# A change to a kernel

A Trainium2 kernel in raw Bass. Each change is traced through the code before it is run; then its result is given, and at the end why.

## The inputs

From the reference program:

~~~python
kernel_name = 'mk_adj_preln_d1_adj_r2_c4dc38'
_drawn_inputs = setup_inputs
def setup_inputs(seed: int=0):
    np.random.seed(seed)
    _w = jnp.asarray
    def _rec_inputs():
        import jax
        import jax.numpy as jnp
        _gk = jax.random.key(seed)
        x = 7.22e-05 + 1 * jax.random.normal(jax.random.fold_in(_gk, 1), (64, 128, 128), jnp.float32)
        _w = (1.0 + jnp.arange(128, dtype=jnp.float32)) ** (-0.5)
        _w = _w / _w.mean()
        _pij = jnp.clip(0.0625 * _w[:, None] * _w[None, :], 0.0, 1.0)
        _a = jax.random.uniform(jax.random.fold_in(_gk, 2), (64, 128, 128)) < _pij
        _af = _a.astype(jnp.float32)
        adj = _af
        _nm = jnp.ones((64, 128), dtype=bool)
        nodemask = jnp.where(_nm, 1.0, 0.0).astype(jnp.float32)
        return (x, adj, nodemask)
    x, adj, nodemask = _rec_inputs()
    def _L0_gnn_setup():
        import jax, jax.numpy as jnp
        import numpy as np
        B, N, D, C, L = (64, 256, 128, 128, 5)
        EDGE_P = 0.02
        def _gru_cell(m, h, w_ih, w_hh, b_ih, b_hh):
            gi = m @ w_ih.T + b_ih
            gh = h @ w_hh.T + b_hh
            i_r, i_z, i_n = jnp.split(gi, 3, axis=-1)
            h_r, h_z, h_n = jnp.split(gh, 3, axis=-1)
            r = jax.nn.sigmoid(i_r + h_r)
            z = jax.nn.sigmoid(i_z + h_z)
            n = jnp.tanh(i_n + r * h_n)
            return (1.0 - z) * n + z * h
        key = jax.random.key(seed)
        ks = jax.random.split(key, 8)
        x = jax.random.normal(ks[0], (B, N, D), dtype=jnp.float32)
        adj = (jax.random.uniform(ks[1], (B, N, N)) < EDGE_P).astype(jnp.float32)
        mask = jnp.ones((B, N), dtype=jnp.float32)
        s = 1.0 / np.sqrt(C).astype(np.float32)
        weight = jax.random.uniform(ks[2], (L, C, C), minval=-s, maxval=s, dtype=jnp.float32)
        w_ih = jax.random.uniform(ks[3], (3 * C, C), minval=-s, maxval=s, dtype=jnp.float32)
        w_hh = jax.random.uniform(ks[4], (3 * C, C), minval=-s, maxval=s, dtype=jnp.float32)
        b_ih = jax.random.uniform(ks[5], (3 * C,), minval=-s, maxval=s, dtype=jnp.float32)
        b_hh = jax.random.uniform(ks[6], (3 * C,), minval=-s, maxval=s, dtype=jnp.float32)
        return dict(x=x, adj=adj, mask=mask, weight=weight, w_ih=w_ih, w_hh=w_hh, b_ih=b_ih, b_hh=b_hh)
    _L0_gnn_all = _L0_gnn_setup()
    _L0_gnn_in = {k: v for k, v in _L0_gnn_all.items() if k in ('weight', 'w_ih', 'w_hh', 'b_ih', 'b_hh')}
    del _L0_gnn_all
    return {'x': x, 'adj': adj, 'nodemask': nodemask, 'L0_gnn_weight': _L0_gnn_in['weight'], 'L0_gnn_w_ih': _L0_gnn_in['w_ih'], 'L0_gnn_w_hh': _L0_gnn_in['w_hh'], 'L0_gnn_b_ih': _L0_gnn_in['b_ih'], 'L0_gnn_b_hh': _L0_gnn_in['b_hh']}
def setup_inputs(seed=0):
    import zlib
    import numpy as np
    out = dict(_drawn_inputs(seed))
    spreads = {}
    factors = {}
    for name, (base, spread) in spreads.items():
        noise = np.random.default_rng([zlib.crc32(name.encode()), seed]).standard_normal(out[name].shape)
        drawn = base * np.exp(spread * noise) if base else spread * noise
        out[name] = jnp.asarray(drawn.astype(out[name].dtype))
    for name, factor in factors.items():
        out[name] = (out[name] * factor).astype(out[name].dtype)
    return out
~~~

## The kernel

This version passes the check below.

~~~python
from contextlib import ExitStack
import concourse.bass as bass
from concourse import mybir
ALU = mybir.AluOpType
ACT = mybir.ActivationFunctionType
AX = mybir.AxisListType
F32 = mybir.dt.float32
F16 = mybir.dt.float16
I32 = mybir.dt.int32
P = 128
TG = 4
TILE = TG * P
GATES = 3
CG = GATES * P
EPS = 1e-05
GROUP = 4
RING = 2 * GROUP
EXPONENT = 0x7F800000
TOP = 2.0 ** 14
def gnn_kernel(nc, x, adj, maskT, fold_lhs, w_ihT, w_hhT, bias_ih, bias_hh, ident, out):
    B = x.shape[0]
    L = fold_lhs.shape[1]
    TILES = B // TG
    LAST = L - 1
    units = [(g * GROUP + s, l) for g in range(TILES // GROUP) for l in range(L) for s in range(GROUP)]
    N = len(units)
    at = {u: K for K, u in enumerate(units)}
    inner = [sum(l < LAST for _, l in units[:K + 1]) for K in range(N)]
    outer = [sum(l == LAST for _, l in units[:K + 1]) for K in range(N)]
    x_t = x.rearrange("(t g) n d -> t n g d", g=TG)
    adj_t = adj.rearrange("(t g) i j -> t i g j", g=TG)
    out_t = out.rearrange("(t g) n d -> t n g d", g=TG)
    with ExitStack() as ctx:
        def sb(name, shape, dt=F32):
            return ctx.enter_context(nc.sbuf_tensor(name, shape, dt))
        def bank(name):
            return ctx.enter_context(nc.psum_tensor(name, [P, TILE], F32))
        def sem(name):
            return ctx.enter_context(nc.semaphore(name))
        x_all = sb("x_all", [P, TILES, TILE])
        adj_in = sb("adj_in", [P, GROUP, TILE])
        mask_sb = sb("mask_sb", [P, B])
        ident_sb = sb("ident_sb", [P, P])
        ones = sb("ones", [P, P])
        fold_in = sb("fold_in", [P, L * P])
        wih_sb = sb("wih_sb", [P, CG])
        whh_sb = sb("whh_sb", [P, CG])
        table_warm = sb("table_warm", [P, 1])
        u_hi = sb("u_hi", [P, CG], F16)
        u_lo = sb("u_lo", [P, CG], F16)
        v_hi = sb("v_hi", [P, L, CG], F16)
        v_lo = sb("v_lo", [P, L, CG], F16)
        b_ih = sb("b_ih", [P, GATES])
        b_hh = sb("b_hh", [P, GATES])
        b_sum = sb("b_sum", [P, GATES])
        b_hn = sb("b_hn", [P, 1])
        w_max = sb("w_max", [P, 3])
        w_bound = sb("w_bound", [P, 2])
        top = sb("top", [P, 1])
        power = sb("power", [P, 1], I32)
        unscale = sb("unscale", [P, 1])
        scale = sb("scale", [P, 1])
        bn = sb("bn", [P, TG, 6])
        mean_var = sb("mean_var", [P, 2, TG, 2])
        var_eps = sb("var_eps", [P, 2, TG])
        eps = sb("eps", [P, TG])
        neg_half = sb("neg_half", [P, TG])
        rstd = sb("rstd", [P, 2, TG])
        h0 = sb("h0", [P, GROUP, TILE])
        a = sb("a", [P, RING, TILE], F16)
        h = sb("h", [P, RING, TILE])
        hp = sb("hp", [P, RING, 2 * TILE], F16)
        nat = ctx.enter_context(nc.sbuf_tensor("nat", [P, RING, 2 * TG, P], F16))
        s_hi = sb("s_hi", [P, 2, TILE], F16)
        s_lo = sb("s_lo", [P, 2, TILE], F16)
        r = sb("r", [P, TILE])
        z = sb("z", [P, 2, TILE])
        rhn = sb("rhn", [P, TILE])
        n = sb("n", [P, 2, TILE])
        diff = sb("diff", [P, 2, TILE])
        zdiff = sb("zdiff", [P, 2, TILE])
        ps_r, ps_z, ps_hn, ps_in = bank("ps_r"), bank("ps_z"), bank("ps_hn"), bank("ps_in")
        ps_s, ps_t, ps_f, ps_v = bank("ps_s"), bank("ps_t"), bank("ps_f"), bank("ps_v")
        x_loaded = [sem(f"x_loaded{i}") for i in range(RING)]
        adj_loaded = [sem(f"adj_loaded{i}") for i in range(GROUP)]
        nat_loaded = [sem(f"nat_loaded{i}") for i in range(RING)]
        stored = sem("stored")
        whh_loaded, wih_loaded, fold_loaded = sem("whh_loaded"), sem("wih_loaded"), sem("fold_loaded")
        bias_loaded, mask_loaded, ident_loaded = sem("bias_loaded"), sem("mask_loaded"), sem("ident_loaded")
        consts_set, w_max_done, bound_mm, top_done = sem("consts_set"), sem("w_max_done"), sem("bound_mm"), sem("top_done")
        w_bound_done, power_done, unscale_done, scale_done = sem("w_bound_done"), sem("power_done"), sem("unscale_done"), sem("scale_done")
        bias_done, u_hi_done, u_lo_done = sem("bias_done"), sem("u_hi_done"), sem("u_lo_done")
        v_mm, v_hi_done, v_lo_done = sem("v_mm"), sem("v_hi_done"), sem("v_lo_done")
        bn_done, aggr_done, var_done, rstd_done = sem("bn_done"), sem("aggr_done"), sem("var_done"), sem("rstd_done")
        h0_done, a_done, t_mm = sem("h0_done"), sem("a_done"), sem("t_mm")
        nat_hi_init, nat_lo_init = sem("nat_hi_init"), sem("nat_lo_init")
        h_hi_init, h_lo_init = sem("h_hi_init"), sem("h_lo_init")
        s_mm, r_mm, z_mm, in_mm, f_mm = sem("s_mm"), sem("r_mm"), sem("z_mm"), sem("in_mm"), sem("f_mm")
        s_hi_done, s_lo_done = sem("s_hi_done"), sem("s_lo_done")
        r_done, z_done, n_done = sem("r_done"), sem("z_done"), sem("n_done")
        rhn_done, npre_done, h_done = sem("rhn_done"), sem("npre_done"), sem("h_done")
        diff_done, zdiff_done, out_done = sem("diff_done"), sem("zdiff_done"), sem("out_done")
        h_hi_done, h_lo_done = sem("h_hi_done"), sem("h_lo_done")
        def block_of(tile_ap, q):
            return tile_ap[:, q * P:(q + 1) * P]
        def h_hi(t):
            return hp[:, t % RING, 0:TILE]
        def h_lo(t):
            return hp[:, t % RING, TILE:2 * TILE]
        def nat_hi(t):
            return nat[:, t % RING, 0:TG].rearrange("p g c -> p (g c)")
        def nat_lo(t):
            return nat[:, t % RING, TG:2 * TG].rearrange("p g c -> p (g c)")
        def prepared_at(K):
            g, l, j = K // (L * GROUP), K // GROUP % L, K % GROUP
            i = l - 1 if g == 0 else l
            t = (g + 1) * GROUP + i
            return (t, j) if 0 <= i < GROUP and t < TILES else (None, j)
        block = ctx.enter_context(nc.Block())
        @block.sync
        def _(sp):
            def load_x(t):
                sp.dma_start(x_all[:, t].rearrange("p (g d) -> p g d", g=TG), x_t[t]).then_inc(x_loaded[t % RING], 16)
            def load_adj(t):
                if t >= GROUP:
                    sp.wait_ge(a_done, t - GROUP + 1)
                sp.dma_start(adj_in[:, t % GROUP].rearrange("p (g d) -> p g d", g=TG), adj_t[t]).then_inc(
                    adj_loaded[t % GROUP], 16)
            def transpose(K):
                t = units[K][0]
                sp.wait_ge(h_lo_done, inner[K])
                sp.dma_start_transpose(nat[:, t % RING], hp[:, t % RING]).then_inc(nat_loaded[t % RING], 16)
            def store(K):
                t = units[K][0]
                sp.wait_ge(out_done, outer[K])
                sp.dma_start(out_t[t], x_all[:, t].rearrange("p (g d) -> p g d", g=TG)).then_inc(stored, 16)
            for t in range(GROUP):
                load_x(t)
                load_adj(t)
            for t in range(GROUP, 2 * GROUP):
                load_x(t)
                load_adj(t)
            for K in range(1, N + 3):
                if K - 1 < N and units[K - 1][1] < LAST:
                    transpose(K - 1)
                if K < N:
                    t, j = prepared_at(K)
                    if t is not None and j == 3 and t + GROUP < TILES:
                        sp.wait_ge(x_loaded[(t + GROUP) % RING], 16 * ((t + GROUP) // RING))
                        load_x(t + GROUP)
                        load_adj(t + GROUP)
                if K >= 3 and units[K - 3][1] == LAST:
                    store(K - 3)
            sp.wait_ge(stored, 16 * TILES)
        @block.tensor
        def _(pe):
            def three(ps, w_hi, w_lo, m_hi, m_lo, start, stop):
                nc.tensor.matmul(ps[:], w_hi, m_hi, start=start, stop=False)
                nc.tensor.matmul(ps[:], w_hi, m_lo, start=False, stop=False)
                return nc.tensor.matmul(ps[:], w_lo, m_hi, start=False, stop=stop)
            def h_product(K, k, ps):
                t = units[K][0]
                three(ps, block_of(u_hi, k), block_of(u_lo, k), h_hi(t), h_lo(t), True, k == 2)
            def h_products(K):
                t, l = units[K]
                if l == 0:
                    pe.wait_ge(h_lo_init, t + 1)
                else:
                    pe.wait_ge(h_lo_done, inner[at[t, l - 1]])
                if K:
                    pe.wait_ge(r_done, K)
                h_product(K, 0, ps_r)
                if K:
                    pe.wait_ge(z_done, K)
                h_product(K, 1, ps_z)
                if K:
                    pe.wait_ge(rhn_done, K)
                h_product(K, 2, ps_hn)
            def s_product(K, k, ps):
                t, l = units[K]
                return three(ps, block_of(v_hi[:, l], k), block_of(v_lo[:, l], k),
                             s_hi[:, K % 2], s_lo[:, K % 2], k == 2, True)
            def aggregate(K):
                t, l = units[K]
                if l == 0:
                    pe.wait_ge(nat_lo_init, t + 1)
                    pe.wait_ge(a_done, t + 1)
                else:
                    pe.wait_ge(nat_loaded[t % RING], 16 * (t // RING * LAST + l))
                if K:
                    pe.wait_ge(s_lo_done, K)
                for q in range(TG):
                    a_q = block_of(a[:, t % RING], q)
                    nc.tensor.matmul(block_of(ps_s, q), block_of(nat_hi(t), q), a_q, start=True, stop=False)
                    last = nc.tensor.matmul(block_of(ps_s, q), block_of(nat_lo(t), q), a_q, start=False, stop=True)
                last.then_inc(s_mm, 1)
            def transpose_first(t):
                pe.wait_ge(h0_done, t + 1)
                if t:
                    pe.wait_ge(h_hi_init, t)
                for q in range(TG):
                    last = nc.tensor.transpose(block_of(ps_t, q), block_of(h0[:, t % GROUP], q), ident_sb[:])
                last.then_inc(t_mm, 1)
            def transpose_last(K):
                t = units[K][0]
                pe.wait_ge(h_done, K + 1)
                if outer[K] > 1:
                    pe.wait_ge(out_done, outer[K] - 1)
                for q in range(TG):
                    last = nc.tensor.transpose(block_of(ps_f, q), block_of(h[:, t % RING], q), ident_sb[:])
                last.then_inc(f_mm, 1)
            def fold(l):
                if l:
                    pe.wait_ge(v_lo_done, l)
                nc.tensor.matmul(ps_v[:, 0:CG], block_of(fold_in, l), wih_sb[:], start=True, stop=True).then_inc(v_mm, 1)
            def first():
                pe.wait_ge(consts_set, 3)
                pe.wait_ge(w_bound_done, 1)
                nc.tensor.matmul(ps_f[:, 0:2], ones[:], w_bound[:], start=True, stop=True).then_inc(bound_mm, 1)
                fold(0)
                pe.wait_ge(ident_loaded, 16)
                transpose_first(0)
                aggregate(0)
                pe.wait_ge(u_lo_done, 1)
            first()
            for K in range(N):
                h_products(K)
                pe.wait_ge(s_lo_done, K + 1)
                if K % GROUP == 0 and K < L * GROUP:
                    pe.wait_ge(v_lo_done, units[K][1] + 1)
                s_product(K, 0, ps_r).then_inc(r_mm, 1)
                s_product(K, 1, ps_z).then_inc(z_mm, 1)
                if K < GROUP - 1:
                    transpose_first(K + 1)
                if K >= 2 and units[K - 2][1] == LAST:
                    transpose_last(K - 2)
                if K + 1 < N:
                    aggregate(K + 1)
                if K:
                    pe.wait_ge(n_done, K)
                s_product(K, 2, ps_in).then_inc(in_mm, 1)
                if K < LAST:
                    fold(K + 1)
                t, j = prepared_at(K)
                if t is not None and j == 3:
                    transpose_first(t)
            transpose_last(N - 2)
            transpose_last(N - 1)
        @block.scalar
        def _(act):
            def natural_high(t):
                act.wait_ge(h0_done, t + 1)
                nc.scalar.activation(nat_hi(t), h0[:, t % GROUP], ACT.Relu).then_inc(nat_hi_init, 1)
            def transposed_high(t):
                act.wait_ge(t_mm, t + 1)
                nc.scalar.activation(h[:, t % RING], ps_t[:], ACT.Relu)
                nc.scalar.activation(h_hi(t), ps_t[:], ACT.Relu).then_inc(h_hi_init, 1)
            def s_high(K):
                act.wait_ge(s_mm, K + 1)
                nc.scalar.copy(s_hi[:, K % 2], ps_s[:]).then_inc(s_hi_done, 1)
            def gate_r(K):
                act.wait_ge(r_mm, K + 1)
                if K:
                    act.wait_ge(rhn_done, K)
                nc.scalar.activation(r[:], ps_r[:], ACT.Sigmoid, bias=b_sum[:, 0:1], scale=unscale[:, 0:1]).then_inc(r_done, 1)
            def gate_z(K):
                act.wait_ge(z_mm, K + 1)
                if K >= 2:
                    act.wait_ge(zdiff_done, K - 1)
                nc.scalar.activation(z[:, K % 2], ps_z[:], ACT.Sigmoid, bias=b_sum[:, 1:2], scale=unscale[:, 0:1]).then_inc(z_done, 1)
            def gate_n(K):
                act.wait_ge(npre_done, K + 1)
                if K >= 2:
                    act.wait_ge(h_done, K - 1)
                nc.scalar.activation(n[:, K % 2], ps_in[:], ACT.Tanh, bias=b_ih[:, 2:3], scale=unscale[:, 0:1]).then_inc(n_done, 1)
            def state_high(K):
                act.wait_ge(h_done, K + 1)
                t = units[K][0]
                nc.scalar.copy(h_hi(t), h[:, t % RING]).then_inc(h_hi_done, 1)
            def v_high(l):
                act.wait_ge(v_mm, l + 1)
                nc.scalar.activation(v_hi[:, l], ps_v[:, 0:CG], ACT.Copy, scale=scale[:, 0:1]).then_inc(v_hi_done, 1)
            def first():
                act.dma_start(whh_sb[:], w_hhT).then_inc(whh_loaded, 16)
                act.dma_start(wih_sb[:], w_ihT).then_inc(wih_loaded, 16)
                act.dma_start(fold_in[:].rearrange("p (l d) -> p l d", l=L), fold_lhs).then_inc(fold_loaded, 16)
                act.wait_ge(consts_set, 2)
                nc.scalar.activation(table_warm[:], eps[:, 0:1], ACT.Sigmoid)
                natural_high(0)
                transposed_high(0)
                act.wait_ge(whh_loaded, 16)
                act.wait_ge(scale_done, 1)
                nc.scalar.activation(u_hi[:], whh_sb[:], ACT.Copy, scale=scale[:, 0:1]).then_inc(u_hi_done, 1)
                v_high(0)
                s_high(0)
                natural_high(1)
                act.wait_ge(bias_done, 2)
            first()
            for K in range(N):
                gate_r(K)
                gate_z(K)
                if K < GROUP - 1:
                    transposed_high(K + 1)
                if K + 1 < N:
                    s_high(K + 1)
                if K < GROUP - 2:
                    natural_high(K + 2)
                if K < LAST:
                    v_high(K + 1)
                gate_n(K)
                t, j = prepared_at(K)
                if t is not None and j == 2:
                    natural_high(t)
                if t is not None and j == 3:
                    transposed_high(t)
                if K and units[K - 1][1] < LAST:
                    state_high(K - 1)
        @block.vector
        def _(dve):
            def moments(t):
                dve.wait_ge(x_loaded[t % RING], 16 * (t // RING + 1))
                if t:
                    dve.wait_ge(aggr_done, t)
                for q in range(TG):
                    last = nc.vector.bn_stats(bn[:, q], block_of(x_all[:, t], q))
                last.then_inc(bn_done, 1)
            def aggregate(t):
                dve.wait_ge(bn_done, t + 1)
                if t >= 2:
                    dve.wait_ge(h0_done, t - 1)
                for q in range(TG):
                    last = nc.vector.bn_aggr(mean_var[:, t % 2, q], bn[:, q])
                last.then_inc(aggr_done, 1)
            def natural_low(t):
                dve.wait_ge(nat_hi_init, t + 1)
                nc.vector.scalar_tensor_tensor(out=nat_lo(t), in0=h0[:, t % GROUP], scalar=0.0, in1=nat_hi(t),
                                               op0=ALU.max, op1=ALU.subtract).then_inc(nat_lo_init, 1)
            def transposed_low(t):
                dve.wait_ge(h_hi_init, t + 1)
                nc.vector.tensor_tensor(h_lo(t), h[:, t % RING], h_hi(t), ALU.subtract).then_inc(h_lo_init, 1)
            def s_low(K):
                dve.wait_ge(s_hi_done, K + 1)
                nc.vector.tensor_tensor(s_lo[:, K % 2], ps_s[:], s_hi[:, K % 2], ALU.subtract).then_inc(s_lo_done, 1)
            def r_times_hn(K):
                dve.wait_ge(r_done, K + 1)
                nc.vector.scalar_tensor_tensor(out=rhn[:], in0=ps_hn[:], scalar=b_hn[:, 0:1], in1=r[:],
                                               op0=ALU.add, op1=ALU.mult).then_inc(rhn_done, 1)
            def n_input(K):
                dve.wait_ge(in_mm, K + 1)
                dve.wait_ge(rhn_done, K + 1)
                nc.vector.tensor_tensor(ps_in[:], ps_in[:], rhn[:], ALU.add).then_inc(npre_done, 1)
            def new_state(K):
                t = units[K][0]
                dve.wait_ge(zdiff_done, K + 1)
                nc.vector.tensor_tensor(h[:, t % RING], n[:, K % 2], zdiff[:, K % 2], ALU.add).then_inc(h_done, 1)
            def state_low(K):
                t = units[K][0]
                dve.wait_ge(h_hi_done, inner[K])
                nc.vector.tensor_tensor(h_lo(t), h[:, t % RING], h_hi(t), ALU.subtract).then_inc(h_lo_done, 1)
            def final(K):
                t = units[K][0]
                if outer[K] == 1:
                    dve.wait_ge(mask_loaded, 16)
                dve.wait_ge(f_mm, outer[K])
                for q in range(TG):
                    x_q = block_of(x_all[:, t], q)
                    last = nc.vector.scalar_tensor_tensor(
                        out=x_q, in0=block_of(ps_f, q), scalar=mask_sb[:, t * TG + q:t * TG + q + 1],
                        in1=x_q, op0=ALU.mult, op1=ALU.add)
                last.then_inc(out_done, 1)
            def v_low(l):
                dve.wait_ge(v_hi_done, l + 1)
                nc.vector.scalar_tensor_tensor(out=v_lo[:, l], in0=ps_v[:, 0:CG], scalar=scale[:, 0:1], in1=v_hi[:, l],
                                               op0=ALU.mult, op1=ALU.subtract).then_inc(v_lo_done, 1)
            def weight_scale():
                dve.wait_ge(whh_loaded, 16)
                nc.vector.tensor_reduce(w_bound[:, 0:1], whh_sb[:], AX.X, ALU.max, apply_absolute_value=True)
                dve.wait_ge(wih_loaded, 16)
                nc.vector.tensor_reduce(w_max[:, 0:1], wih_sb[:], AX.X, ALU.max, apply_absolute_value=True)
                dve.wait_ge(fold_loaded, 16)
                nc.vector.tensor_reduce(w_max[:, 1:2], fold_in[:], AX.X, ALU.max,
                                        apply_absolute_value=True).then_inc(w_max_done, 1)
                dve.wait_ge(w_max_done, 1)
                nc.vector.tensor_tensor(w_bound[:, 1:2], w_max[:, 0:1], w_max[:, 1:2], ALU.mult).then_inc(w_bound_done, 1)
            def scale_from_bound():
                dve.wait_ge(bound_mm, 1)
                nc.vector.tensor_reduce(top[:], ps_f[:, 0:2], AX.X, ALU.max).then_inc(top_done, 1)
                dve.wait_ge(top_done, 1)
                nc.vector.tensor_scalar(power[:], top[:].bitcast(I32), EXPONENT, None, ALU.bitwise_and).then_inc(power_done, 1)
                dve.wait_ge(power_done, 1)
                nc.vector.tensor_scalar(unscale[:], power[:].bitcast(F32), 1.0 / TOP, 2.0 ** -100, ALU.mult,
                                        ALU.max).then_inc(unscale_done, 1)
                dve.wait_ge(unscale_done, 1)
                nc.vector.reciprocal(scale[:], unscale[:]).then_inc(scale_done, 1)
            def u_low():
                dve.wait_ge(u_hi_done, 1)
                nc.vector.scalar_tensor_tensor(out=u_lo[:], in0=whh_sb[:], scalar=scale[:, 0:1], in1=u_hi[:],
                                               op0=ALU.mult, op1=ALU.subtract).then_inc(u_lo_done, 1)
            def biases():
                dve.wait_ge(bias_loaded, 32)
                nc.vector.tensor_tensor(b_sum[:], b_ih[:], b_hh[:], ALU.add).then_inc(bias_done, 1)
                nc.vector.tensor_scalar(b_hn[:], b_hh[:, 2:3], scale[:, 0:1], None, ALU.mult).then_inc(bias_done, 1)
            def first():
                moments(0)
                aggregate(0)
                weight_scale()
                moments(1)
                aggregate(1)
                scale_from_bound()
                natural_low(0)
                transposed_low(0)
                u_low()
                dve.wait_ge(scale_done, 1)
                biases()
                v_low(0)
                s_low(0)
                natural_low(1)
                dve.wait_ge(bias_done, 2)
            first()
            for K in range(N + 1):
                if K < N:
                    if K < GROUP - 2:
                        moments(K + 2)
                        aggregate(K + 2)
                    r_times_hn(K)
                    if K < GROUP - 1:
                        transposed_low(K + 1)
                    n_input(K)
                    if K + 1 < N:
                        s_low(K + 1)
                    if K < LAST:
                        v_low(K + 1)
                if K:
                    new_state(K - 1)
                if K < N:
                    if K < GROUP - 2:
                        natural_low(K + 2)
                    t, j = prepared_at(K)
                    if t is not None and j == 0:
                        moments(t)
                    if t is not None and j == 1:
                        aggregate(t)
                    if t is not None and j == 3:
                        natural_low(t)
                        transposed_low(t)
                if K >= 2 and units[K - 2][1] == LAST:
                    final(K - 2)
                if K and units[K - 1][1] < LAST:
                    state_low(K - 1)
            final(N - 1)
        @block.gpsimd
        def _(pool):
            def inverse_std(t):
                pool.wait_ge(aggr_done, t + 1)
                if t >= 2:
                    pool.wait_ge(h0_done, t - 1)
                nc.gpsimd.tensor_tensor(var_eps[:, t % 2], mean_var[:, t % 2, :, 1], eps[:], ALU.add).then_inc(var_done, 1)
                pool.wait_ge(var_done, t + 1)
                nc.gpsimd.tensor_tensor(rstd[:, t % 2], var_eps[:, t % 2], neg_half[:], ALU.pow).then_inc(rstd_done, 1)
            def layernorm(t):
                pool.wait_ge(rstd_done, t + 1)
                if t >= GROUP:
                    pool.wait_ge(nat_lo_init, t - GROUP + 1)
                    pool.wait_ge(t_mm, t - GROUP + 1)
                for q in range(TG):
                    last = nc.gpsimd.tensor_scalar(block_of(h0[:, t % GROUP], q), block_of(x_all[:, t], q),
                                                   mean_var[:, t % 2, q, 0:1], rstd[:, t % 2, q:q + 1],
                                                   ALU.subtract, ALU.mult)
                last.then_inc(h0_done, 1)
            def adjacency(t):
                pool.wait_ge(adj_loaded[t % GROUP], 16 * (t // GROUP + 1))
                if t >= RING:
                    pool.wait_ge(s_mm, at[t - RING, LAST] + 1)
                nc.gpsimd.tensor_scalar(a[:, t % RING], adj_in[:, t % GROUP], 0.0, 0.0, ALU.is_equal, ALU.is_equal).then_inc(a_done, 1)
            def change(K):
                t = units[K][0]
                pool.wait_ge(n_done, K + 1)
                if K >= 2:
                    pool.wait_ge(h_done, K - 1)
                nc.gpsimd.tensor_tensor(diff[:, K % 2], h[:, t % RING], n[:, K % 2], ALU.subtract).then_inc(diff_done, 1)
                pool.wait_ge(diff_done, K + 1)
                nc.gpsimd.tensor_tensor(zdiff[:, K % 2], z[:, K % 2], diff[:, K % 2], ALU.mult).then_inc(zdiff_done, 1)
            def first():
                nc.gpsimd.memset(eps[:], EPS).then_inc(consts_set, 1)
                nc.gpsimd.memset(neg_half[:], -0.5).then_inc(consts_set, 1)
                nc.gpsimd.memset(ones[:], 1.0).then_inc(consts_set, 1)
                pool.dma_start(ident_sb[:], ident).then_inc(ident_loaded, 16)
                pool.dma_start(b_ih[:], bias_ih).then_inc(bias_loaded, 16)
                pool.dma_start(b_hh[:], bias_hh).then_inc(bias_loaded, 16)
                pool.dma_start(mask_sb[:], maskT).then_inc(mask_loaded, 16)
                pool.wait_ge(consts_set, 2)
                for t in range(GROUP):
                    inverse_std(t)
                    layernorm(t)
                    adjacency(t)
            first()
            for K in range(N):
                change(K)
                t, j = prepared_at(K)
                if t is not None and j == 1:
                    inverse_std(t)
                    layernorm(t)
                if t is not None and j == 2:
                    adjacency(t)
def kernel(x, adj, nodemask, L0_gnn_weight, L0_gnn_w_ih, L0_gnn_w_hh, L0_gnn_b_ih, L0_gnn_b_hh):
    import numpy as np
    import concourse.bacc as bacc
    from concourse.bass_utils import run_bass_kernel_spmd
    nc = bacc.Bacc("TRN2", target_bir_lowering=False, num_devices=1)
    laid_out = {
        "x": np.asarray(x),
        "adj": np.asarray(adj),
        "maskT": np.asarray(nodemask).T,
        "fold_lhs": np.asarray(L0_gnn_weight).transpose(2, 0, 1),
        "w_ihT": np.asarray(L0_gnn_w_ih).T,
        "w_hhT": np.asarray(L0_gnn_w_hh).T,
        "bias_ih": np.asarray(L0_gnn_b_ih).reshape(GATES, P).T,
        "bias_hh": np.asarray(L0_gnn_b_hh).reshape(GATES, P).T,
        "ident": np.eye(P, dtype=np.float32),
    }
    arrays, args = {}, []
    for name, a in laid_out.items():
        a = np.ascontiguousarray(a)
        arrays[f"in_{name}"] = a
        args.append(nc.dram_tensor(f"in_{name}", a.shape, mybir.dt.from_np(a.dtype), kind="ExternalInput").ap())
    out = nc.dram_tensor("out_0", np.asarray(x).shape, F32, kind="ExternalOutput").ap()
    gnn_kernel(nc, *args, out)
    r = run_bass_kernel_spmd(nc, [arrays], core_ids=[0])
    return r.results[0]["out_0"]
~~~

## The check

Each version is built for the chip and then run in the instruction-level simulator with its race detector on. The run must end, and the outputs must be finite and agree with the reference within bounds. A version can fail by a data race, a semaphore race, a deadlock, NaN or inf, wrong values, a read of memory that it has not written, or a refusal by the build. The simulator fills memory that was never written with NaN and refuses most reads of bytes that still belong to an earlier tile.

## Change 1, to the kernel above

~~~diff
--- before.py
+++ after.py
@@ -41,6 +41,7 @@
         adj_in = sb("adj_in", [P, GROUP, TILE])
         mask_sb = sb("mask_sb", [P, B])
         ident_sb = sb("ident_sb", [P, P])
+        ident_16 = sb("ident_16", [P, P], F16)
         ones = sb("ones", [P, P])
         fold_in = sb("fold_in", [P, L * P])
         wih_sb = sb("wih_sb", [P, CG])
@@ -80,10 +81,10 @@
         diff = sb("diff", [P, 2, TILE])
         zdiff = sb("zdiff", [P, 2, TILE])
         ps_r, ps_z, ps_hn, ps_in = bank("ps_r"), bank("ps_z"), bank("ps_hn"), bank("ps_in")
-        ps_s, ps_t, ps_f, ps_v = bank("ps_s"), bank("ps_t"), bank("ps_f"), bank("ps_v")
+        ps_s, ps_t, ps_f = bank("ps_s"), bank("ps_t"), bank("ps_f")
+        ps_n = ctx.enter_context(nc.psum_tensor("ps_n", [P, 2 * TILE], F16))
         x_loaded = [sem(f"x_loaded{i}") for i in range(RING)]
         adj_loaded = [sem(f"adj_loaded{i}") for i in range(GROUP)]
-        nat_loaded = [sem(f"nat_loaded{i}") for i in range(RING)]
         stored = sem("stored")
         whh_loaded, wih_loaded, fold_loaded = sem("whh_loaded"), sem("wih_loaded"), sem("fold_loaded")
         bias_loaded, mask_loaded, ident_loaded = sem("bias_loaded"), sem("mask_loaded"), sem("ident_loaded")
@@ -101,6 +102,8 @@
         rhn_done, npre_done, h_done = sem("rhn_done"), sem("npre_done"), sem("h_done")
         diff_done, zdiff_done, out_done = sem("diff_done"), sem("zdiff_done"), sem("out_done")
         h_hi_done, h_lo_done = sem("h_hi_done"), sem("h_lo_done")
+        ident_16_done, n_mm = sem("ident_16_done"), sem("n_mm")
+        nat_done = sem("nat_done")
         def block_of(tile_ap, q):
             return tile_ap[:, q * P:(q + 1) * P]
         def h_hi(t):
@@ -126,10 +129,6 @@
                     sp.wait_ge(a_done, t - GROUP + 1)
                 sp.dma_start(adj_in[:, t % GROUP].rearrange("p (g d) -> p g d", g=TG), adj_t[t]).then_inc(
                     adj_loaded[t % GROUP], 16)
-            def transpose(K):
-                t = units[K][0]
-                sp.wait_ge(h_lo_done, inner[K])
-                sp.dma_start_transpose(nat[:, t % RING], hp[:, t % RING]).then_inc(nat_loaded[t % RING], 16)
             def store(K):
                 t = units[K][0]
                 sp.wait_ge(out_done, outer[K])
@@ -141,8 +140,6 @@
                 load_x(t)
                 load_adj(t)
             for K in range(1, N + 3):
-                if K - 1 < N and units[K - 1][1] < LAST:
-                    transpose(K - 1)
                 if K < N:
                     t, j = prepared_at(K)
                     if t is not None and j == 3 and t + GROUP < TILES:
@@ -186,7 +183,7 @@
                     pe.wait_ge(nat_lo_init, t + 1)
                     pe.wait_ge(a_done, t + 1)
                 else:
-                    pe.wait_ge(nat_loaded[t % RING], 16 * (t // RING * LAST + l))
+                    pe.wait_ge(nat_done, inner[at[t, l - 1]])
                 if K:
                     pe.wait_ge(s_lo_done, K)
                 for q in range(TG):
@@ -209,14 +206,24 @@
                 for q in range(TG):
                     last = nc.tensor.transpose(block_of(ps_f, q), block_of(h[:, t % RING], q), ident_sb[:])
                 last.then_inc(f_mm, 1)
+            def transpose_inner(K):
+                t = units[K][0]
+                pe.wait_ge(h_lo_done, inner[K])
+                if inner[K] == 1:
+                    pe.wait_ge(ident_16_done, 1)
+                else:
+                    pe.wait_ge(nat_done, inner[K] - 1)
+                for q in range(2 * TG):
+                    last = nc.tensor.transpose(block_of(ps_n, q), block_of(hp[:, t % RING], q), ident_16[:])
+                last.then_inc(n_mm, 1)
             def fold(l):
                 if l:
                     pe.wait_ge(v_lo_done, l)
-                nc.tensor.matmul(ps_v[:, 0:CG], block_of(fold_in, l), wih_sb[:], start=True, stop=True).then_inc(v_mm, 1)
+                nc.tensor.matmul(ps_f[:, 0:CG], block_of(fold_in, l), wih_sb[:], start=True, stop=True).then_inc(v_mm, 1)
             def first():
                 pe.wait_ge(consts_set, 3)
                 pe.wait_ge(w_bound_done, 1)
-                nc.tensor.matmul(ps_f[:, 0:2], ones[:], w_bound[:], start=True, stop=True).then_inc(bound_mm, 1)
+                nc.tensor.matmul(ps_in[:, 0:2], ones[:], w_bound[:], start=True, stop=True).then_inc(bound_mm, 1)
                 fold(0)
                 pe.wait_ge(ident_loaded, 16)
                 transpose_first(0)
@@ -234,6 +241,8 @@
                     transpose_first(K + 1)
                 if K >= 2 and units[K - 2][1] == LAST:
                     transpose_last(K - 2)
+                if K >= 2 and units[K - 2][1] < LAST:
+                    transpose_inner(K - 2)
                 if K + 1 < N:
                     aggregate(K + 1)
                 if K:
@@ -279,7 +288,7 @@
                 nc.scalar.copy(h_hi(t), h[:, t % RING]).then_inc(h_hi_done, 1)
             def v_high(l):
                 act.wait_ge(v_mm, l + 1)
-                nc.scalar.activation(v_hi[:, l], ps_v[:, 0:CG], ACT.Copy, scale=scale[:, 0:1]).then_inc(v_hi_done, 1)
+                nc.scalar.activation(v_hi[:, l], ps_f[:, 0:CG], ACT.Copy, scale=scale[:, 0:1]).then_inc(v_hi_done, 1)
             def first():
                 act.dma_start(whh_sb[:], w_hhT).then_inc(whh_loaded, 16)
                 act.dma_start(wih_sb[:], w_ihT).then_inc(wih_loaded, 16)
@@ -293,6 +302,8 @@
                 nc.scalar.activation(u_hi[:], whh_sb[:], ACT.Copy, scale=scale[:, 0:1]).then_inc(u_hi_done, 1)
                 v_high(0)
                 s_high(0)
+                act.wait_ge(ident_loaded, 16)
+                nc.scalar.copy(ident_16[:], ident_sb[:]).then_inc(ident_16_done, 1)
                 natural_high(1)
                 act.wait_ge(bias_done, 2)
             first()
@@ -357,6 +368,10 @@
                 t = units[K][0]
                 dve.wait_ge(h_hi_done, inner[K])
                 nc.vector.tensor_tensor(h_lo(t), h[:, t % RING], h_hi(t), ALU.subtract).then_inc(h_lo_done, 1)
+            def state_natural(K):
+                t = units[K][0]
+                dve.wait_ge(n_mm, inner[K])
+                nc.vector.tensor_copy(nat[:, t % RING].rearrange("p g c -> p (g c)"), ps_n[:]).then_inc(nat_done, 1)
             def final(K):
                 t = units[K][0]
                 if outer[K] == 1:
@@ -370,7 +385,7 @@
                 last.then_inc(out_done, 1)
             def v_low(l):
                 dve.wait_ge(v_hi_done, l + 1)
-                nc.vector.scalar_tensor_tensor(out=v_lo[:, l], in0=ps_v[:, 0:CG], scalar=scale[:, 0:1], in1=v_hi[:, l],
+                nc.vector.scalar_tensor_tensor(out=v_lo[:, l], in0=ps_f[:, 0:CG], scalar=scale[:, 0:1], in1=v_hi[:, l],
                                                op0=ALU.mult, op1=ALU.subtract).then_inc(v_lo_done, 1)
             def weight_scale():
                 dve.wait_ge(whh_loaded, 16)
@@ -384,7 +399,7 @@
                 nc.vector.tensor_tensor(w_bound[:, 1:2], w_max[:, 0:1], w_max[:, 1:2], ALU.mult).then_inc(w_bound_done, 1)
             def scale_from_bound():
                 dve.wait_ge(bound_mm, 1)
-                nc.vector.tensor_reduce(top[:], ps_f[:, 0:2], AX.X, ALU.max).then_inc(top_done, 1)
+                nc.vector.tensor_reduce(top[:], ps_in[:, 0:2], AX.X, ALU.max).then_inc(top_done, 1)
                 dve.wait_ge(top_done, 1)
                 nc.vector.tensor_scalar(power[:], top[:].bitcast(I32), EXPONENT, None, ALU.bitwise_and).then_inc(power_done, 1)
                 dve.wait_ge(power_done, 1)
@@ -425,6 +440,8 @@
                     r_times_hn(K)
                     if K < GROUP - 1:
                         transposed_low(K + 1)
+                    if K >= 2 and units[K - 2][1] < LAST:
+                        state_natural(K - 2)
                     n_input(K)
                     if K + 1 < N:
                         s_low(K + 1)
~~~

### Trace

1. The hunks, in the diff's order:
   - Adds `ident_16`, [128,128] fp16 in SBUF.
   - Drops bank `ps_v`; adds `ps_n`, [128,1024] fp16 in PSUM.
   - Drops the semaphores `nat_loaded[8]`; adds `ident_16_done`, `n_mm`, `nat_done`.
   - Sync queue: removes `transpose(K)`, its `h_lo_done` wait and its call.
   - PE `aggregate` now waits `nat_done, inner[at[t, l - 1]]`.
   - PE gains `transpose_inner`, called with K-2 before `aggregate(K + 1)`.
   - `fold` moves from `ps_v` to `ps_f`, together with the reads in `v_high` and `v_low`.
   - The bound matmul moves from `ps_f` to `ps_in`, together with its reduce.
   - ACT fills `ident_16` in `first`.
   - DVE gains `state_natural(K - 2)` between `transposed_low` and `n_input`.

2. Constants: B=64, so TILES=16; L=5, LAST=4; N=80. Units 0..3 are tiles 0..3 at l=0, units 16..19 are the same tiles at l=4, and units 76..79 are the last ones. The inner units are 64 in all.

3. Space. The added SBUF is 256 bytes per partition; the large buffers (`x_all` 32 KiB; `h`, `hp`, `nat` 16 KiB each) leave the total near 147 KiB, far below the limit. In PSUM, `ps_n` takes 1024×2 = 2048 bytes, one bank; with r, z, hn, in, s, t, f that makes eight. It fits exactly.

4. Are the operands legal? `transpose(block_of(ps_n, q), block_of(hp[:, t % RING], q), ident_16[:])` has fp16 output, input and identity. The Trainium skill's PSUM page says transposes write the input dtype uncast, and that 2-byte elements are written in pairs as 4-byte words, each landing at its own address when the step is one, the run even and the start 4-byte aligned. Each block starts at q·256 bytes with 128 elements, so all pairs are aligned. Such a transpose clears the bank's bits and overwrites, never adding; nothing accumulates in `ps_n`. The DVE copy reads fp16 from PSUM, legal at element alignment, and writes SBUF. All legal.

5. Is the layout the same? The DMA gave nat[p, b, c] = hp[c, 128b+p] over eight blocks, hi in 0..3 and lo in 4..7. PE block q gives out[p, c] = hp[c, 128q+p] at columns 128q+c, and the copy's `p g c -> p (g c)` view maps that to nat[p, q, c]. Same values, fp16 moved exactly.

6. Who writes `ident_16` before its first read? ACT waits `ident_loaded, 16`, copies and increments `ident_16_done`; the first `transpose_inner(0)` at K=2 has inner[0]=1 and takes the branch `pe.wait_ge(ident_16_done, 1)`. Later transposes follow on the same PE queue.

7. Can the new waits form a cycle? First trip, K=2: PE does the products, `transpose_first(3)`, then `transpose_inner(0)` waiting `h_lo_done` 1. That comes from `state_low(0)` at the end of DVE trip 1, after `h_hi_done` 1 from the end of ACT trip 1. Those need `npre_done` 2, hence in_mm 2, issued by PE in trip 1. Nothing in them needs PE trip 2. DVE trip 2 does `r_times_hn(2)` from r_mm issued before the transpose, `transposed_low(3)` from `transpose_first(3)` also before it, then `state_natural(0)` on n_mm 1. Only then `n_input(2)`, whose in_mm 3 follows on PE. Closed.

8. Middle trip, K=18: `transpose_last(16)` replaces the inner one, while K=17 handled unit 15, the 16th inner. K=19..21 have no inner work; K=22 takes unit 20, inner 17, and waits nat_done 16, which was reached at DVE trip 17. Last: unit 75 at K=77, inner 64; `aggregate(79)` at K=78 waits nat_done inner[75]=64, incremented in DVE trip 77. In general `aggregate(K+1)` needs unit K-3, transposed at PE trip K-1 and copied in DVE trip K-1 before `n_input(K-1)`. No cycle here either.

9. Is `ps_n` overwritten while DVE still reads it? Each later `transpose_inner` waits `nat_done, inner[K] - 1`, the completion of the preceding copy. The bank is never shared in time.

10. Is `hp` rewritten under the PE's read? `state_high` of (t,l+1), unit K, waits `h_done` K+1, which rests on n_done, npre_done and in_mm of K, issued on PE after `transpose_inner(K-4)`; the skill's TensorE page gives matmuls start and completion in program order. `state_low` follows `h_hi_done`. Tile t+8 overwrites a group later. Ordered.

11. Is `nat` overwritten under a reader? `state_natural(K)` waits n_mm, after `aggregate(K)` on PE. ACT's `natural_high(t+8)` comes after that tile's l=4 aggregate, itself gated on nat_done, has reached ACT through `s_mm` in the preceding group. This covers both the earlier DVE write and the PE reads.

12. Does `ps_f` mix two uses? `fold(l)` waits `v_lo_done, l`; ACT reads, then DVE after `v_hi_done`. The first `transpose_last` is at K=18, while PE at K=16 waited `v_lo_done, 5`. All fold readers are finished.

13. Does `ps_in` lose the bound? The reduce precedes `top_done`, the scale and `u_low`; PE waits `u_lo_done, 1` before the loop, and `s_product(0, 2, ps_in)` starts after it with start set. Safe.

14. What went with the SP transposes? Their `h_lo_done` pacing. Can `load_x(8)` increment `x_loaded[0]` past a pending wait? SP waits x_loaded[0]≥16 itself, and `load_adj(7)` before it waited a_done 4, which follows layernorm(3) and so moments(0..3). In general `load_adj(t-1)` waits a_done t-4, which implies moments(t-5), later than the moments(t-8) required. `load_adj(t)` waits a_done t-3, so the slot's preceding adj wait has passed. At K=19 the load for tile 11 waits a_done 8 from pool trip 18, independent of stores. The semaphores stay ordered.

15. Weighing: no step left a fault. The riskiest new access is the single-bank `ps_n` shared by PE and DVE, closed by `pe.wait_ge(nat_done, inner[K] - 1)` and `dve.wait_ge(n_mm, inner[K])`. The remaining doubt is a builder rule on fp16 PSUM that is not printed. The forecast is a pass.

Verdict before the run: it passes the check (chance of passing: 91 in 100).

### Result

The version passed the check. It also gave the right result on a Trainium2 chip.

## Why change 1 passed

A near version failed with a data race:

~~~text
PsumBankConflict: PSUM bank conflict (core 0): DVE READ(ps_n) and the earlier Activation READ(ps_n) both use PSUM bank 7, partitions 0-31, and nothing orders them: the earlier instruction is Activation instruction #34 and engine DVE is only synchronized with Activation instructions through #33.
Prior Instruction I-3913 : ACT TensorCopy wait:S[n_mm]>=1 out=[dt.float16@nat_set:[[8192, 128], [1, 512]]] in=[dt.float16@ps_n_set:[[1024, 128], [1, 512]]]  update:S[nat_hi_done]++1
Current Instruction I-5195 : DVE TensorCopy wait:S[n_mm]>=1 out=[dt.float16@nat_set+512:[[8192, 128], [1, 512]]] in=[dt.float16@ps_n_set+512:[[1024, 128], [1, 512]]]  update:S[nat_lo_done]++1
~~~

From that version to this one (the hunks that bear on the fault; 3 others are left out):

~~~diff
--- before.py
+++ after.py
@@ -214,6 +213,5 @@
                     pe.wait_ge(ident_16_done, 1)
                 else:
-                    pe.wait_ge(nat_hi_done, inner[K] - 1)
-                    pe.wait_ge(nat_lo_done, inner[K] - 1)
+                    pe.wait_ge(nat_done, inner[K] - 1)
                 for q in range(2 * TG):
                     last = nc.tensor.transpose(block_of(ps_n, q), block_of(hp[:, t % RING], q), ident_16[:])
@@ -289,8 +287,4 @@
                 t = units[K][0]
                 nc.scalar.copy(h_hi(t), h[:, t % RING]).then_inc(h_hi_done, 1)
-            def state_natural_high(K):
-                t = units[K][0]
-                act.wait_ge(n_mm, inner[K])
-                nc.scalar.copy(nat_hi(t), ps_n[:, 0:TILE]).then_inc(nat_hi_done, 1)
             def v_high(l):
                 act.wait_ge(v_mm, l + 1)
@@ -319,6 +313,4 @@
                 if K < GROUP - 1:
                     transposed_high(K + 1)
-                if K >= 2 and units[K - 2][1] < LAST:
-                    state_natural_high(K - 2)
                 if K + 1 < N:
                     s_high(K + 1)
@@ -377,8 +369,8 @@
                 dve.wait_ge(h_hi_done, inner[K])
                 nc.vector.tensor_tensor(h_lo(t), h[:, t % RING], h_hi(t), ALU.subtract).then_inc(h_lo_done, 1)
-            def state_natural_low(K):
+            def state_natural(K):
                 t = units[K][0]
                 dve.wait_ge(n_mm, inner[K])
-                nc.vector.tensor_copy(nat_lo(t), ps_n[:, TILE:2 * TILE]).then_inc(nat_lo_done, 1)
+                nc.vector.tensor_copy(nat[:, t % RING].rearrange("p g c -> p (g c)"), ps_n[:]).then_inc(nat_done, 1)
             def final(K):
                 t = units[K][0]
~~~

The likeliest break was `ps_n`: [128, 1024] fp16 is 2048 bytes per partition, one whole PSUM bank, now used by PE and DVE in turn. In `transpose_inner` the PE waits `pe.wait_ge(nat_done, inner[K] - 1)` before it writes the bank again. DVE waits `dve.wait_ge(n_mm, inner[K])` before one `tensor_copy` of all 1024 columns. PE and DVE are the only engines on the bank, and each waits for the other.

The near version split that copy. ACT copied `ps_n[:, 0:TILE]` and DVE copied `ps_n[:, TILE:2 * TILE]`, both after the same `n_mm` wait, with nothing between them. The message names that pair: I-3913 on ACT and I-5195 on DVE, both reads, bank 7, disjoint columns. The later diff removes `state_natural_high` and widens the DVE copy to both halves.

The deciding rule is in the message and on the Trainium skill's PSUM page: two engines on one bank and quadrant collide, reads against reads and disjoint columns included, so a shared bank needs an order. By that page, reads that meet in this way on the chip raise `PSUM_COLLISION` and mostly return wrong data; no chip run of the near version is shown, whereas this version also gave the right result on one.

The trace in hindsight. The forecast was right. Step 9 decided it, with step 15: the bank "is never shared in time", closed by the `nat_done` and `n_mm` waits. Neither step asked about two readers, but only DVE reads `ps_n` here.

Step 3 is false in one number: "near 147 KiB". The printed shapes sum to 147,792 bytes per partition, about 144.3 KiB; the limit stays far off and the verdict is untouched. The other recounts hold: 64 inner units, unit 75 as the last of them, and `nat_done` 16 for unit 20.

The result settles the open doubt of step 15, a builder rule on fp16 PSUM: the fp16 transposes into `ps_n` built and ran.

To carry over. When a change moves a transpose onto the PE and through a PSUM bank, list every engine that reads or writes that bank and find the wait that orders each pair, two readers of disjoint columns included.
